# A change to a kernel

A Trainium2 kernel in raw Bass. Each change is traced through the code before it is run; then its result is given, and at the end why.

## The inputs

From the reference program:

~~~python
kernel_name = 'mk_xattn_ffn_d1_seqx_r2_1772a6'
~~~

The reference program's inputs, by name, type and shape:

~~~text
x: float32 [4, 2048, 512]
ctx_1024: float32 [4, 154, 512]
L0_xattn_Wq: float32 [1024, 512]
L0_xattn_Wk: float32 [512, 512]
L0_xattn_Wv: float32 [256, 512]
L0_xattn_Wo: float32 [512, 512]
L0_xattn_lam: float32 []
L0_xattn_g: float32 [512]
L0_ffn_ln1_g: float32 [512]
L0_ffn_ln1_b: float32 [512]
L0_ffn_w1: float32 [2048, 512]
L0_ffn_b1: float32 [2048]
L0_ffn_ln2_g: float32 [2048]
L0_ffn_ln2_b: float32 [2048]
L0_ffn_w2: float32 [512, 2048]
L0_ffn_b2: float32 [512]
~~~

## The kernel

This version passes the check below. Parts that the changes do not touch are left out, as marked.

~~~python
import math
from contextlib import ExitStack
import concourse.bass as bass
from concourse import mybir
F32 = mybir.dt.float32
F16 = mybir.dt.float16
ALU = mybir.AluOpType
ACT = mybir.ActivationFunctionType
AX = mybir.AxisListType
P = 128
D = 512
KD = D // P
BATCH, T, S = 4, 2048, 154
H, KV, DH = 16, 8, 32
HID = 2048
JH = HID // P
TB = 512
TT = TB // P
NBLK = BATCH * T // TB
BLK_PER_BATCH = T // TB
UNITS = 2 * H
KUNITS = 2 * KV
QM = UNITS * DH // P
# ... lines 24 to 29 left out
WSCALE = 256.0
ASCALE = 16.0
EPS = 1e-5
LAMBDA_INIT = 0.8 - 0.6 * math.exp(-0.3 * 12)
UPB = 3
TBLK = -(-UNITS // UPB)
NT = TT * TBLK
# ... lines 37 to 43 stand in the diff
    "q3 t30 t31 q4 ys r0 m0 yr q5 m1 q6 q7 yt m2 m3").split()]
MSHARE = [range(0, 8), range(8, 20), range(20, 32), range(32, NT)]
QLATE = 6
WCHUNK = 4
TFIRST = 1
TLAST = TFIRST + -(-NT // TSTEP) - 1
PAIR = 2 * UPT
QDMA = 3 * UPT * 16
def key_unit(slot):
    u = UPT * ORDER[slot // UPT] + slot % UPT
    return u // H * KV + (u % H) // (H // KV)
def maxima_beside(j):
    first = TSTEP * (j - TFIRST)
    return list(range(max(first, 0), max(min(first + TSTEP, NT), 0)))
def wait(eng, sem, c, per, k):
    if isinstance(c, int) and c * per + k <= 0:
        return
    eng.wait_ge(sem, c * per + k)
def build(nc, x, ctx, wq, wk, wv, wo, lam, g, ln1_g, ln1_b, w1, b1, ln2_g, ln2_b, w2, b2, out):
    x_blk = x.rearrange("b t d -> (b t) d").rearrange("(c s p) d -> c p s d", s=TT, p=P)
    out_blk = out.rearrange("b t d -> (b t) d").rearrange("(c s p) d -> c p s d", s=TT, p=P)
    k_store = nc.dram_tensor("k_store", (STKM, KUNITS, BATCH, SPAD), F16, kind="Internal").ap()
    v_store = nc.dram_tensor("v_store", (BATCH, P, KV * DH + QM // 2 * P), F32, kind="Internal").ap()
    VM = KV * DH
    with ExitStack() as es:
        def sb(name, shape, dt):
            return es.enter_context(nc.sbuf_tensor(name, shape, dt))
        def sem(name):
# ... lines 72 to 77 stand in the diff
        w1T, w2T = sb("w1T", [P, KD, HID], F16), sb("w2T", [P, JH, D], F16)
        ident, ident16 = sb("ident", [P, P], F32), sb("ident16", [P, P], F16)
        ones, ones_rest = sb("ones", [P, P], F32), sb("ones_rest", [P, P], F32)
        neghalf = sb("neghalf", [P, TT], F32)
# ... lines 82 to 88 left out
        wabs, wmean = sb("wabs", [P, 2, WCHUNK], F32), sb("wmean", [P, 2], F32)
        wtotal = sb("wtotal", [P, 2], F32)
        wscale, wstep = sb("wscale", [P, 2], F32), sb("wstep", [P, 2], F32)
        b1ln16 = sb("b1ln16", [P, KD, 2], F16)
        g2_row, out_const = sb("g2_row", [P, D], F32), sb("out_const", [P, D], F32)
        k_max, k_att = sb("k_max", [P, KUNITS, SPAD], F16), sb("k_att", [P, KUNITS, SPAD], F16)
        v_att = sb("v_att", [P, VM + QM // 2 * P], F32)
        stack_raw = sb("stack_raw", [P, UNITS * TB // 2], F32)
        stack = stack_raw[:].bitcast(F16).rearrange("p (u t) -> p u t", u=UNITS)
        ctxT = stack_raw[:, 0:KD * BATCH * S].rearrange("p (k b s) -> p k b s", k=KD, b=BATCH)
        o1 = KD * BATCH * S
# ... lines 100 to 106 stand in the diff
        w2n = arena[:, JH * D:2 * JH * D].rearrange("p (r h) -> p r h", r=KD)
        cut = [0]
        def part(words):
            cut[0] += words
            assert cut[0] <= 2 * HID * D // P
            return arena[:, cut[0] - words:cut[0]]
        x_in = part(TT * D).rearrange("p (s d) -> p s d", s=TT)
        q32 = part(2 * TB).rearrange("p (b t) -> p b t", b=2)
        xrows16 = part(KD * TB).bitcast(F16).rearrange("p (e k t) -> p e k t", e=2, k=KD)
        xhat = part(TT * D).rearrange("p (s d) -> p s d", s=TT)
        x_res = part(TT * D).rearrange("p (s d) -> p s d", s=TT)
        probs_words = 2 * 5 * TB
        probs_raw = part(probs_words)
        probs = probs_raw.rearrange("p (b n t) -> p b n t", b=2, n=5)
        gelu_t = probs_raw[:, 0:2 * TB].rearrange("p (b t) -> p b t", b=2)
        gsq_t = probs_raw[:, 2 * TB:4 * TB].rearrange("p (b t) -> p b t", b=2)
        gg16 = probs_raw[:, 4 * TB:7 * TB].bitcast(F16).rearrange("p (b e t) -> p b e t", b=3, e=2)
# ... lines 124 to 126 left out
        q16 = sb("q16", [P, 2, 2, TB], F16)
# ... lines 128 to 146 left out
        negmaxT = sb("negmaxT", [2 * UNITS, TB], F16)
        stats = sb("stats", [P, 2, TT, 6], F32)
        gate = sb("gate", [P, 1], F32)
        table = sb("table", [P, 2], F32)
        mv = sb("mv", [P, 2, TT, 2], F32)
        var = sb("var", [P, 4, TT], F32)
        rstd = sb("rstd", [P, 4, TT], F32)
# ... lines 154 to 156 left out
        s_ident0, s_ident, s_consts = sem("ident_zero"), sem("ident_ready"), sem("consts_ready")
        s_vec, s_vect, s_vecc = sem("vectors_loaded"), sem("vectors_transposed"), sem("vectors_copied")
        s_w = [sem(f"ffn_weights_loaded{n}") for n in range(2 * WCHUNK)]
        s_stage = [sem(f"stage_loaded{n}") for n in range(NSTG)]
        s_tile, s_tile_hi, s_tile_out = sem("tile_transposed"), sem("tile_hi"), sem("tile_out")
        s_gcol = sem("g_scaled")
        s_kv, s_k_hi, s_k_lo = sem("kv_product"), sem("k_hi"), sem("k_lo")
# ... lines 164 to 169 stand in the diff
        s_b1ln, s_l2, s_pick, s_lnrow, s_lncopy, s_spread, s_bias, s_rows = (sem(n) for n in (
            "b1ln_split", "ln2_split", "pick_ready", "ln2_product", "ln2_copied", "ln2_spread", "bias_ready", "rows_ready"))
        s_xin, s_xres, s_kmax, s_katt, s_vatt = (sem(n) for n in (
            "x_in_loaded", "x_res_loaded", "k_max_loaded", "k_att_loaded", "v_att_loaded"))
        s_st1, s_ag1, s_var1, s_rstd1, s_xhat1 = (sem(n) for n in (
            "ln1_stats", "ln1_aggr", "ln1_var", "ln1_rstd", "ln1_rows"))
        s_xt, s_xt_hi, s_xt_lo = sem("x_transposed"), sem("x_hi"), sem("x_lo")
        s_q, s_q_hi, s_q_lo = sem("q_product"), sem("q_hi"), sem("q_lo")
        s_pair_seen = sem("q_pair_seen")
        s_qst = [sem("even_pair_stacked"), sem("odd_pair_stacked")]
        s_t, s_tmax, s_nmhi, s_nmlo, s_nmt, s_nmc, s_nmst = (sem(n) for n in (
            "row_scores", "row_max", "negmax_hi", "negmax_lo", "negmax_transposed", "negmax_copied", "negmax_stacked"))
        s_s, s_p, s_pv, s_ol1, s_o2, s_ol2, s_inv, s_att = (sem(n) for n in (
            "scores", "probs", "values_done", "first_copied", "second_values_read", "second_read", "inverse_sum", "attn_ready"))
        s_q32, s_y, s_diff = sem("q_copied"), sem("ffn_out_read"), sem("attn_unscaled")
        s_att_hi, s_att_lo, s_sq, s_sqsum = sem("attn_hi"), sem("attn_lo"), sem("attn_square"), sem("attn_square_sum")
        s_rms, s_var2, s_rstd2, s_rsc = sem("rms_sum"), sem("rms_var"), sem("rms_rstd"), sem("rms_scaled")
        s_wo, s_mid, s_st2, s_ag2, s_var3, s_rstd3, s_xhat2 = (sem(n) for n in (
            "out_projected", "mid_ready", "ln2_stats", "ln2_aggr", "ln2_var", "ln2_rstd", "ln2_rows"))
        s_ht, s_ht_hi, s_ht_lo = sem("h_transposed"), sem("h_hi"), sem("h_lo")
        s_f1, s_gelu, s_gsq, s_gg_hi, s_gg_lo, s_acc = (sem(n) for n in (
            "hidden", "gelu", "gelu_square", "gelu_hi", "gelu_lo", "gelu_summed"))
        s_f2, s_sums, s_gln, s_rstd4, s_const, s_out, s_stored = (sem(n) for n in (
            "ffn_out", "gelu_sums", "gelu_ln_step", "gelu_rstd", "const_added", "out_ready", "out_stored"))
        s_gstep, s_gscaled, s_shift = sem("gelu_ln_small_step"), sem("gelu_ln_scaled"), sem("shift_added")
        tiles = [(ctx[b, r:r + n, :], n, "ctx", (b, r)) for b in range(BATCH) for r, n in ((0, P), (P, SR))]
        tiles += [(wk[r * P:(r + 1) * P, :], P, "wk", r) for r in range(D // P)]
        tiles += [(wv[r * P:(r + 1) * P, :], P, "wv", r) for r in range(VM // P)]
        tiles += [(wq[r * P:(r + 1) * P, :], P, "wq", r) for r in range(QM)]
        tiles += [(wo[r * P:(r + 1) * P, :], P, "wo", r) for r in range(KD)]
        N_KV_TILES = 2 * BATCH + D // P + VM // P
        KGRP = [(m, pair) for m in range(KUNITS * DH // P) for pair in range(BATCH // 2)]
        NTERN = 2 * JH
        NVEC = len(vec_src) + 2
        T_WQ, T_WO = N_KV_TILES, N_KV_TILES + QM
        TERN_BANK = (4, 6, 7)
        def keys_beside(n):
            return [g for g in range(len(KGRP)) if T_WQ + g // 2 == n]
        def values_beside(n):
            return [b for b in range(BATCH) if T_WQ + len(KGRP) // 2 + b == n]
        def ternary_out(copy, n):
            src = ps[:, TERN_BANK[n % 3], 0:TB // 2].bitcast(F16).rearrange("p (k r) -> p k r", k=KD)
            if n < JH:
# ... lines 213 to 218 stand in the diff
            r, q = divmod(n - JH, KD)
            return w2n[:, r, q * D:(q + 1) * D], 1
        block = es.enter_context(nc.Block())
        @block.sync
        def _(sp):
# ... lines 224 to 229 left out
            def setup():
                for n, (src, rows, _, _) in enumerate(tiles):
                    if n >= NSTG:
                        sp.wait_ge(s_tile, n - NSTG + 1)
                    sp.dma_start(stage[0:rows, n % NSTG, :], src).then_inc(s_stage[n % NSTG], 16)
                    if n == 3:
                        for at, (src, n_rows) in zip(vec_at, vec_src):
                            sp.dma_start(vec_rows[at:at + n_rows, :], src.rearrange("(k p) -> k p", p=P)).then_inc(s_vec, 16)
                        sp.dma_start(neglam[:], lam.rearrange("(a b) -> a b", a=1).broadcast_to([P, 1])).then_inc(s_vec, 16)
                        sp.dma_start(out_const[:], b2.rearrange("(a d) -> a d", a=1).broadcast_to([P, D])).then_inc(s_vec, 16)
                    c = n - WFIRST
                    if 0 <= c < WCHUNK:
                        sp.dma_start(w1n[:, c * JH // WCHUNK:(c + 1) * JH // WCHUNK, :], w1.rearrange(
                            "(c r p) d -> c p r d", p=P, c=WCHUNK)[c]).then_inc(s_w[c], 16)
                    elif WCHUNK <= c < 2 * WCHUNK:
                        r = c - WCHUNK
                        sp.dma_start(w2n[:, r, :], w2.rearrange("(r p) h -> r p h", p=P)[r]).then_inc(s_w[c], 16)
# ... lines 247 to 258 left out
                for half in range(2):
                    sp.wait_ge(s_kst[half], 16 * 3 * KUNITS // UPT // 2)
                    sp.wait_ge(s_vst[half], 16 * BATCH // 2)
# ... lines 262 to 267 left out
            def load_k_max(c, b):
                wait(sp, s_t, c, NT, 0)
                sp.dma_start(k_max[0:STKM], k_store[:, :, b, :]).then_inc(s_kmax, 16)
            def load_kv_att(c, b):
                wait(sp, s_pv, c, QM, 0)
# ... lines 273 to 277 left out
            def load_x_res(c):
                wait(sp, s_stored, c, 16 * TT, 0)
                sp.dma_start(x_res, x_blk[c]).then_inc(s_xres, 16)
            def stack_queries(c, p, before):
                wait(sp, s_q_lo, c, QM, 2 * p + 2)
                if before is not None:
                    sp.sem_inc(s_pair_seen, 1)
                    wait(sp, s_s, before, 2 * QM, 4 * p + 4)
# ... lines 286 to 295 left out
            def store(c):
                for tt in range(TT):
                    wait(sp, s_out, c, TT, tt + 1)
                    sp.dma_start(out_blk[c][:, tt, :], x_res[:, tt, :]).then_inc(s_stored, 16)
# ... lines 300 to 316 left out
            for p in range(QM // 2):
# ... lines 318 to 326 left out
        def _(pool):
            def setup():
                pool.memset(ident[:], 0.0).then_inc(s_ident0, 1)
                pool.wait_ge(s_ident0, 1)
                pool.affine_select(out=ident[:], in_=ident[:], compare_op=ALU.not_equal, fill=1.0, base=0,
# ... lines 332 to 340 stand in the diff
                pool.tensor_tensor(pair[:, n % 2, 1, :], q32[:, n % 2, :], pair[:, n % 2, 0, :],
                                   ALU.subtract).then_inc(s_q_lo, 1)
            def sum_squares(c, mp):
# ... lines 344 to 346 left out
                if mp == 1:
                    wait(pool, s_rms, c, 1, 0)
                    pool.tensor_tensor(sq_acc[:], attn_sq[:, 0, :], attn_sq[:, 1, :], ALU.add).then_inc(s_sqsum, 1)
                else:
                    wait(pool, s_sqsum, c, KD - 1, mp - 1)
                    pool.tensor_tensor(sq_acc[:], sq_acc[:], attn_sq[:, mp % 2, :], ALU.add).then_inc(s_sqsum, 1)
            def add_constant(c):
                wait(pool, s_xhat2, c, TT, TT)
                for tt in range(TT):
                    ins = pool.tensor_tensor(x_res[:, tt, :], x_res[:, tt, :], out_const[:], ALU.add)
                ins.then_inc(s_const, 1)
            def sum_gelu(c, j):
                wait(pool, s_gsq, c, JH, j + 1)
                if j == 1:
                    wait(pool, s_sums, c, 1, 0)
                    for e, src in ((0, gelu_t), (1, gsq_t)):
                        ins = pool.tensor_tensor(acc[:, e, :], src[:, 0, :], src[:, 1, :], ALU.add)
                else:
                    wait(pool, s_acc, c, JH - 1, j - 1)
                    for e, src in ((0, gelu_t), (1, gsq_t)):
                        ins = pool.tensor_tensor(acc[:, e, :], acc[:, e, :], src[:, j % 2, :], ALU.add)
                ins.then_inc(s_acc, 1)
            def iteration(i, ahead, ahead2):
                for what, n in STEPS:
                    if what == "q" and ahead:
                        q_lo(i + 1, n)
                    elif what == "a":
                        sum_squares(i, n)
                    elif what == "l" and n == 0 and ahead2:
                        power(0, s_var1, s_rstd1, i + 2)
# ... lines 377 to 383 stand in the diff
                add_constant(i)
                for j in range(1, JH):
                    sum_gelu(i, j)
                power(3, s_gln, s_rstd4, i)
# ... lines 388 to 394 left out
            for at, (what, n) in enumerate(PROLOGUE):
# ... lines 396 to 399 left out
                elif what == "xs":
# ... lines 401 to 411 left out
        def _(act):
            def setup():
                act.wait_ge(s_consts, 1)
                act.wait_ge(s_gcol, 1)
                for n, (_, rows, kind, at) in enumerate(tiles):
# ... lines 417 to 421 left out
                    elif kind in ("wk", "wv"):
                        dst = wkT if kind == "wk" else wvT
                        act.copy(dst[:, :, at * P:(at + 1) * P], bank).then_inc(s_tile_hi, 1)
                    elif kind == "wq":
                        act.mul(wqT_hi[:, :, at * P:(at + 1) * P], bank, WSCALE).then_inc(s_tile_hi, 1)
# ... lines 427 to 431 left out
                    for g in keys_beside(n):
# ... lines 433 to 435 left out
                            act.wait_ge(s_kst[m % 2], 16 * 3 * (m // 2))
                        if g == 0:
# ... lines 438 to 443 stand in the diff
                    act.copy(xrows16[:, 0, :, tt * P:(tt + 1) * P],
                             ps[:, tt, :].rearrange("p (k t) -> p k t", k=KD)).then_inc(s_xt_hi, 1)
            def q_hi(c, n):
                p = n // 2
                wait(act, s_q, c, QM, n + 1)
                if n >= 2:
                    wait(act, s_q_lo, c, QM, n - 1)
                if n % 2 == 0:
# ... lines 452 to 458 stand in the diff
                if gi % 2:
                    return
                wait(act, s_pv, c, QM, gi + 1)
                wait(act, s_ol2, c, KD, gi // 2)
                act.copy(o_first, ps[:, B_O, :])
                act.copy(l_first, ps[:, B_L, :]).then_inc(s_ol1, 1)
            def exponentials(c, gi):
                buf = gi % 2
                wait(act, s_s, c, 2 * QM, 2 * gi + 1)
                if gi >= 2:
                    wait(act, s_pv, c, QM, gi - 1)
                act.activation(probs[:, buf, 0:2, :], ps[:, 0:2, :], ACT.Exp).then_inc(s_p, 1)
                wait(act, s_s, c, 2 * QM, 2 * gi + 2)
                act.activation(probs[:, buf, 2:5, :], ps[:, 2:5, :], ACT.Exp).then_inc(s_p, 1)
            def attn_hi(c, mp):
                wait(act, s_att, c, KD, mp + 1)
                act.mul(attn16[:, 0, mp, :], attn[:, mp % 2, :], ASCALE).then_inc(s_att_hi, 1)
# ... lines 476 to 482 left out
            def h_hi(c, ahead):
                wait(act, s_ht, c, 1, 1)
                if ahead:
                    wait(act, s_qst[0], c + 1, QDMA * QM // 4, QDMA * QM // 4)
# ... lines 487 to 525 left out
            for what, n in PROLOGUE:
                if what == "t":
                    act.wait_ge(s_ternT, n + 1)
                    ternary_out(act.copy, n).then_inc(s_ternC, 1)
                elif what == "xt":
                    x_hi(0)
                elif what == "q":
                    if n == 0:
                        for half in range(2):
                            act.wait_ge(s_kst[half], 16 * 3 * KUNITS // UPT // 2)
# ... lines 536 to 544 left out
        def _(dve):
            def setup():
# ... lines 547 to 557 left out
                dve.tensor_scalar(pick[:, 1, :], pick[:, 0, :], -1.0, 1.0, ALU.mult, ALU.add).then_inc(s_pick, 1)
# ... lines 559 to 568 left out
                dve.tensor_scalar(neglam[:], neglam[:], -1.0, None, ALU.mult).then_inc(s_gcol, 1)
                for n, (_, rows, kind, at) in enumerate(tiles):
                    bank = ps[:, n % 4, :].rearrange("p (k r) -> p k r", k=KD)
                    if kind == "wq":
                        dve.wait_ge(s_tile_hi, n + 1)
                        cols = slice(at * P, (at + 1) * P)
                        dve.scalar_tensor_tensor(wqT_lo[:, :, cols], bank, WSCALE, wqT_hi[:, :, cols],
                                                 ALU.mult, ALU.subtract).then_inc(s_tile_out, 1)
                    elif kind == "wo":
                        dve.wait_ge(s_tile_hi, n + 1)
                        cols = slice(at * P, (at + 1) * P)
                        for k in range(KD):
                            ins = dve.scalar_tensor_tensor(woT_lo[:, k, cols], bank[:, k, :], g_col[:, k:k + 1],
                                                           woT_hi[:, k, cols], ALU.mult, ALU.subtract)
                        ins.then_inc(s_tile_out, 1)
                    for g in keys_beside(n):
                        m, pair = KGRP[g]
                        dve.wait_ge(s_k_hi, g + 1)
# ... lines 587 to 598 stand in the diff
                            dve.wait_ge(s_vst[b % 2], 16 * (b // 2))
                        bank = ps[:, 6 + b % 2, :]
                        dve.tensor_copy(v_new[:, b % 2, 0:VM], bank[:, 0:VM]).then_inc(s_vnew, 1)
                        for i in range(UPT):
                            rows = slice(DH * i, DH * i + SR)
                            src = bank[rows, VM:2 * VM].rearrange("p (m e d) -> p m e d", e=2, d=DH)[:, :, i // 2, :]
                            dst = v_new[rows, b % 2, VM:].rearrange("p (m e d) -> p m e d", e=UPT, d=DH)[:, :, i, :]
                            dve.tensor_copy(dst, src).then_inc(s_vnew, 1)
# ... lines 607 to 617 left out
                dve.tensor_reduce(wtotal[:], ps[:, 5, 0:2 * WCHUNK].rearrange("p (w c) -> p w c", w=2), AX.X,
                                  ALU.add).then_inc(s_scale, 1)
                dve.wait_ge(s_scale, 1)
                dve.tensor_scalar(wmean[:], wtotal[:], 1.0 / (HID * D), EPS, ALU.mult, ALU.max).then_inc(s_scale, 1)
# ... lines 622 to 625 left out
            def ternary(n):
                src, w = natural(n)
# ... lines 628 to 639 left out
            def ternary_vectors():
# ... lines 641 to 644 left out
                parts = bias_sums[:, 0, :].rearrange("p (j e) -> p j e", e=2)
                dve.wait_ge(s_bias, 2)
                dve.tensor_tensor(bias_sums[:, 1, 0:JH], parts[:, :, 0], parts[:, :, 1], ALU.add).then_inc(s_bias, 1)
                dve.wait_ge(s_bias, 3)
                dve.scalar_tensor_tensor(bias1, bias_sums[:, 1, 0:JH], wstep[:, 0:1], bias1, ALU.mult,
                                         ALU.add).then_inc(s_bias, 1)
                dve.wait_ge(s_spread, 1)
                dve.tensor_copy(g2_row[:], ps[:, 1, :]).then_inc(s_rows, 1)
                dve.scalar_tensor_tensor(out_const[:], ps[:, 2, :], wstep[:, 1:2], out_const[:], ALU.mult,
                                         ALU.add).then_inc(s_rows, 1)
            def ln1_stats(c):
# ... lines 656 to 665 left out
                dve.tensor_scalar(var[:, 0, :], mv[:, 0, :, 1], EPS, None, ALU.add).then_inc(s_var1, 1)
            def ln1_rows(c):
                wait(dve, s_rstd1, c, 1, 1)
                for tt in range(TT):
                    dve.tensor_scalar(x_in[:, tt, :], x_in[:, tt, :], mv[:, 0, tt, 0:1], rstd[:, 0, tt:tt + 1],
                                      ALU.subtract, ALU.mult).then_inc(s_xhat1, 1)
            def x_lo(c):
                for tt in range(TT):
                    wait(dve, s_xt_hi, c, TT, tt + 1)
                    cols = slice(tt * P, (tt + 1) * P)
                    dve.tensor_tensor(xrows16[:, 1, :, cols], ps[:, tt, :].rearrange("p (k t) -> p k t", k=KD),
                                      xrows16[:, 0, :, cols], ALU.subtract).then_inc(s_xt_lo, 1)
            def row_max(c, tb):
                b, tt = divmod(tb, TT)
                u0, u1 = UPB * b, min(UPB * b + UPB, UNITS)
                wait(dve, s_t, c, NT, tb + 1)
                dve.tensor_reduce(negmax[:, tt, u0:u1],
                                  ps[:, B_O + tb % 2, 0:(u1 - u0) * S].rearrange("p (u s) -> p u s", s=S),
                                  AX.X, ALU.max, negate=True).then_inc(s_tmax, 1)
            def split_maxima(c):
                wait(dve, s_tmax, c, NT, NT)
                wait(dve, s_nmt, c, 1, 0)
                dve.tensor_scalar(negmax16[:, :, 0, :], negmax[:], 1.0 / MSCALE, None, ALU.mult).then_inc(s_nmhi, 1)
                wait(dve, s_nmhi, c, 1, 1)
                dve.scalar_tensor_tensor(negmax16[:, :, 1, :], negmax[:], 1.0 / MSCALE, negmax16[:, :, 0, :],
                                         ALU.mult, ALU.subtract).then_inc(s_nmlo, 1)
            def copy_maxima(c):
                wait(dve, s_nmt, c, 1, 1)
                wait(dve, s_nmst, c, 32, 0)
                dve.tensor_copy(negmaxT[:], ps[0:2 * UNITS, B_O, 0:TB // 2].bitcast(F16)).then_inc(s_nmc, 1)
            def normalise(c, gi):
# ... lines 697 to 700 left out
                wait(dve, s_pv, c, QM, gi + 1)
                wait(dve, s_att, c, KD, mp)
                dve.tensor_tensor(cross_b, ps[:, B_O, :], l_first, ALU.mult).then_inc(s_o2, 1)
                dve.tensor_tensor(cross_a, ps[:, B_L, :], o_first, ALU.mult)
                dve.tensor_tensor(l_prod, ps[:, B_L, :], l_first, ALU.mult).then_inc(s_ol2, 1)
                wait(dve, s_ol2, c, KD, mp + 1)
                dve.scalar_tensor_tensor(cross_a, cross_b, neglam[:, 0:1], cross_a, ALU.mult, ALU.add).then_inc(s_diff, 1)
# ... lines 708 to 711 left out
                dve.tensor_tensor(attn[:, mp % 2, :], cross_a, l_prod, ALU.mult).then_inc(s_att, 1)
            def attn_lo(c, mp):
                wait(dve, s_att_hi, c, KD, mp + 1)
                dve.scalar_tensor_tensor(attn16[:, 1, mp, :], attn[:, mp % 2, :], ASCALE, attn16[:, 0, mp, :],
                                         ALU.mult, ALU.subtract).then_inc(s_att_lo, 1)
            def mid_rows(c):
                wait(dve, s_rms, c, 1, 1)
                dve.tensor_scalar(var[:, 1, :], ps[:, B_O, 0:TT], 1.0 / D, EPS, ALU.mult, ALU.add).then_inc(s_var2, 1)
                wait(dve, s_rstd2, c, 1, 1)
                dve.tensor_scalar(rms_scale[:], rstd[:, 1, :], (1.0 - LAMBDA_INIT) / (ASCALE * WSCALE), None,
# ... lines 722 to 744 stand in the diff
                for k in range(KD):
                    wait(dve, s_ht_hi, c, KD, k + 1)
                    dve.scalar_tensor_tensor(rows16[:, 1, k, :], ps[:, B_H + k, :], g1_col[:, k:k + 1],
                                             rows16[:, 0, k, :], ALU.mult, ALU.subtract).then_inc(s_ht_lo, 1)
            def gelu_lo(c, j):
                wait(dve, s_gg_hi, c, JH, j + 1)
                dve.scalar_tensor_tensor(gg16[:, j % 3, 1, :], gelu_t[:, j % 2, :], g2_col[:, j:j + 1],
                                         gg16[:, j % 3, 0, :], ALU.mult, ALU.subtract).then_inc(s_gg_lo, 1)
            def finish(c):
                G = 4
                wait(dve, s_sums, c, 1, 1)
                dve.tensor_scalar(mean_g[:], ps[:, B_H, 0:TT], 1.0 / HID, None, ALU.mult).then_inc(s_gstep, 1)
                wait(dve, s_gstep, c, G, 1)
                dve.tensor_tensor(meansq_g[:], mean_g[:], mean_g[:], ALU.mult).then_inc(s_gstep, 1)
                wait(dve, s_gstep, c, G, 2)
                dve.scalar_tensor_tensor(var_g[:], ps[:, B_H, TT:2 * TT], 1.0 / HID, meansq_g[:], ALU.mult,
                                         ALU.subtract).then_inc(s_gstep, 1)
                wait(dve, s_gstep, c, G, 3)
                dve.tensor_scalar(var[:, 3, :], var_g[:], EPS, None, ALU.add).then_inc(s_gln, 1)
                wait(dve, s_rstd4, c, 1, 1)
                dve.tensor_scalar(scale_g[:], rstd[:, 3, :], wstep[:, 1:2], None, ALU.mult).then_inc(s_gstep, 1)
                wait(dve, s_gstep, c, G, 4)
                dve.scalar_tensor_tensor(shift_g[:], mean_g[:], -1.0, scale_g[:], ALU.mult, ALU.mult).then_inc(s_gscaled, 1)
                wait(dve, s_const, c, 1, 1)
                wait(dve, s_f2, c, JH, JH)
                for tt in range(TT):
                    dve.scalar_tensor_tensor(x_res[:, tt, :], ps[:, tt, :], scale_g[:, tt:tt + 1], x_res[:, tt, :],
                                             ALU.mult, ALU.add).then_inc(s_y, 1)
                wait(dve, s_gscaled, c, 1, 1)
                for tt in range(TT):
                    wait(dve, s_y, c, TT, tt + 1)
                    dve.scalar_tensor_tensor(x_res[:, tt, :], g2_row[:], shift_g[:, tt:tt + 1], x_res[:, tt, :],
                                             ALU.mult, ALU.add).then_inc(s_out, 1)
# ... lines 778 to 824 left out
        def _(pe):
            def setup():
# ... lines 827 to 829 left out
                for n, (_, rows, kind, at) in enumerate(tiles):
                    pe.wait_ge(s_stage[n % NSTG], 16 * (n // NSTG + 1))
# ... lines 832 to 840 left out
                    for g in keys_beside(n):
                        m, pair = KGRP[g]
                        if g == 0:
                            pe.wait_ge(s_tile_hi, T_WQ - VM // P)
# ... lines 845 to 851 left out
                    for b in values_beside(n):
                        if b == 0:
                            pe.wait_ge(s_tile_hi, T_WQ)
# ... lines 855 to 859 left out
                        for i in range(UPT):
                            for k in range(KD):
# ... lines 862 to 868 stand in the diff
                pe.wait_ge(s_consts, 1)
                pe.wait_ge(s_vnew, 5 * BATCH)
                pe.wait_ge(s_tile_hi, len(tiles))
                pe.wait_ge(s_tile_out, sum(t[2] in ("wq", "wo") for t in tiles))
            def ternary(n):
                pe.wait_ge(s_tern[n % 2], n // 2 + 1)
                if n >= 3:
                    pe.wait_ge(s_ternC, n - 2)
                for k in range(KD):
                    ins = pe.transpose(ps[:, TERN_BANK[n % 3], 0:TB // 2].bitcast(F16)[:, k * P:(k + 1) * P],
                                       tern[:, n % 4, k * P:(k + 1) * P], ident16[:])
                ins.then_inc(s_ternT, 1)
            def ternary_vectors():
                pe.wait_ge(s_ternC, NTERN)
                pe.wait_ge(s_xt_lo, TT)
# ... lines 884 to 899 left out
            def split_product(dst, w_hi, w_lo, r_hi, r_lo, first, last):
                pe.matmul(dst, w_hi, r_hi, start=first, stop=False)
                pe.matmul(dst, w_hi, r_lo, start=False, stop=False)
                return pe.matmul(dst, w_lo, r_hi, start=False, stop=last)
# ... lines 904 to 908 left out
                        ins = pe.transpose(ps[:, tt, k * P:(k + 1) * P], x_in[:, tt, k * P:(k + 1) * P], ident[:])
                    ins.then_inc(s_xt, 1)
# ... lines 911 to 920 stand in the diff
                b, tt = divmod(tb, TT)
                u0, u1 = UPB * b, min(UPB * b + UPB, UNITS)
# ... lines 923 to 925 left out
                if tt == 0 and (b == 0 or p > (u0 - 1) // PAIR):
                    wait(pe, s_qst[p % 2], c, QDMA * QM // 4, QDMA * (p // 2 + 1))
                if tb >= 2:
                    wait(pe, s_tmax, c, NT, tb - 1)
# ... lines 930 to 939 left out
            def scores(c, gi):
                if gi == 0:
                    wait(pe, s_nmst, c, 32, 32)
                    wait(pe, s_katt, c, 16, 16)
                else:
                    wait(pe, s_p, c, 2 * QM, 2 * gi)
                for i in range(UPT):
                    u = UPT * gi + i
                    if gi == 0 and not (isinstance(c, int) and c == 0):
# ... lines 949 to 952 left out
                for i in range(UPT):
                    u = UPT * gi + i
# ... lines 955 to 961 stand in the diff
                    wait(pe, s_vatt, c, 16, 16)
                elif gi % 2:
                    wait(pe, s_ol1, c, KD, gi // 2 + 1)
                else:
                    wait(pe, s_o2, c, KD, gi // 2)
                for i in range(UPT):
                    kv = (UPT * m + i) // (H // KV)
                    pe.matmul(ps[DH * i:DH * i + DH, B_O, :], v_att[:, kv * DH:(kv + 1) * DH], probs[:, buf, i, :],
                              start=True, stop=False)
# ... lines 971 to 976 stand in the diff
            def rms_sums(c):
                wait(pe, s_sqsum, c, KD - 1, KD - 1)
# ... lines 979 to 982 left out
            def out_projection(c, tt, pairs):
                wait(pe, s_att_lo, c, KD, pairs[-1] + 1)
                cols = slice(tt * P, (tt + 1) * P)
                for k in pairs:
                    ins = split_product(ps[:, tt, :], attn16[:, 0, k, cols], attn16[:, 1, k, cols], woT_hi[:, k, :],
# ... lines 988 to 990 left out
            def h_transposes(c, ahead):
                if ahead:
                    wait(pe, s_q32, c + 1, QM, QM)
# ... lines 994 to 1024 left out
            def iteration(i, ahead, ahead2):
                for what, n in STEPS:
                    if what == "q" and ahead:
                        queries(i + 1, n)
# ... lines 1029 to 1035 stand in the diff
                out_projection(i, 1, (3,))
                rms_sums(i)
                out_projection(i, 2, (3,))
# ... lines 1039 to 1044 stand in the diff
                    wait(pe, s_mid, i, TT, TT)
                    x_transposes(i + 2)
                for j in range(JH):
                    beside = maxima_beside(j) if ahead else []
# ... lines 1049 to 1055 left out
                    if ahead and j == TLAST + 1:
# ... lines 1057 to 1061 left out
            for what, n in PROLOGUE:
                if what == "t":
                    ternary(n)
                elif what == "xt":
                    x_transposes(0)
# ... lines 1067 to 1076 stand in the diff
                    pe.wait_ge(s_bias, 4)
                    pe.wait_ge(s_rows, 2)
                    x_transposes(1)
# ... lines 1080 to 1104 left out
~~~

## The check

Each version is built for the chip and then run in the instruction-level simulator with its race detector on. The run must end, and the outputs must be finite and agree with the reference within bounds. A version can fail by a data race, a semaphore race, a deadlock, NaN or inf, wrong values, a read of memory that it has not written, or a refusal by the build. The simulator fills memory that was never written with NaN and refuses most reads of bytes that still belong to an earlier tile. The race detector takes semaphore waits and drains, with what follows from them, as order. Queue order serves between TensorE's matmuls and transposes, except in the row-tile case below; on another engine it does not order a compute instruction's write after an earlier compute instruction's read, whatever the distance. It also counts as data races, when nothing orders them, two engines on one PSUM bank and 32-partition quadrant, reads included; two matmuls from different row tiles of one tiling mode into one bank and quadrant; and two Pool instructions in which different Q7 cores both read or both write the same 16 partitions, the cores being counted from each operand's start partition. A wait on an engine's compute instruction covers its earlier compute instructions. Most reads of SBUF or PSUM bytes last written under another tensor's name are refused, padding included.

## Change 1, to the kernel above

~~~diff
--- before.py
+++ after.py
@@ -37,7 +37,7 @@
 TSTEP = 4
 ORDER = [m for p in range(QM // 2) for m in (p, p + QM // 2)]
 STEPS = [(w[0], int(w[1])) for w in (
-    "q0 s0 q1 s1 v0 s2 v1 s3 v2 q2 a0 s4 v3 l0 s5 v4 q3 l1 a1 s6 v5 q4 s7 v6 q5 a2 v7 a3").split()]
+    "q0 q1 s0 q2 s1 v0 s2 v1 s3 v2 a0 s4 v3 l0 s5 v4 q3 l1 a1 s6 v5 q4 s7 v6 q5 a2 v7 a3").split()]
 WFIRST = 13
 PROLOGUE = [(w.rstrip("0123456789"), int(w.lstrip("tqmrxys") or 0)) for w in (
     " ".join(f"t{n}" for n in range(18)) + " xs t18 t19 xr t20 t21 xt t22 t23 q0 t24 t25 q1 t26 t27 q2 t28 t29 "
@@ -72,6 +72,8 @@
             return es.enter_context(nc.semaphore(name))
         ps = es.enter_context(nc.psum_tensor("ps", [P, 8, 512], F32))
         B_SREST, B_Q, B_O, B_L = 4, 5, 6, 7
+        def query_bank(n):
+            return B_L if n in (1, QM - 1) else B_Q
         B_H = 4
         wqT_hi, wqT_lo = sb("wqT_hi", [P, KD, 2 * H * DH], F16), sb("wqT_lo", [P, KD, 2 * H * DH], F16)
         woT_hi, woT_lo = sb("woT_hi", [P, KD, D], F16), sb("woT_lo", [P, KD, D], F16)
@@ -100,7 +102,7 @@
         wkT = stack_raw[:, o1:o1 + KD * D].rearrange("p (k n) -> p k n", k=KD)
         wvT = stack_raw[:, o1 + KD * D:o1 + KD * (D + VM)].rearrange("p (k n) -> p k n", k=KD)
         o2 = o1 + KD * (D + VM)
-        NSTG = 4
+        NSTG = 5
         stage = stack_raw[:, o2:o2 + NSTG * D].rearrange("p (n d) -> p n d", n=NSTG)
         arena = sb("arena", [P, 2 * HID * D // P], F32)
         w1n = arena[:, 0:JH * D].rearrange("p (r d) -> p r d", r=JH)
@@ -164,6 +166,7 @@
         s_kst, s_vst = [sem("k_stored0"), sem("k_stored1")], [sem("v_stored0"), sem("v_stored1")]
         s_krst, s_vnew = sem("key_rows_stored"), sem("v_new")
         s_krows, s_v0 = sem("key_rows"), sem("v_cleared")
+        s_aabs = sem("abs_summed_by_scalar")
         s_abs, s_abssum, s_scale = sem("abs_summed"), sem("abs_total"), sem("scale_step")
         s_sign, s_ternT, s_ternC = sem("sign_ready"), sem("ternary_transposed"), sem("ternary_copied")
         s_tern = [sem("even_ternary_ready"), sem("odd_ternary_ready")]
@@ -213,6 +216,8 @@
                 return copy(w1T[:, :, n * P:(n + 1) * P], src)
             r, q = divmod(n - JH, KD)
             return copy(w2T[:, KD * q:KD * q + KD, r * P:(r + 1) * P], src)
+        def ffn_piece(g):
+            return arena[:, g * JH * D // WCHUNK:(g + 1) * JH * D // WCHUNK]
         def natural(n):
             if n < JH:
                 return w1n[:, n, :], 0
@@ -332,9 +337,11 @@
                                    pattern=[[-1, P]], channel_multiplier=1).then_inc(s_ident, 1)
                 pool.memset(neghalf[:], -0.5).then_inc(s_ident, 1)
                 pool.wait_ge(s_ident, 2)
-            def power(slot, ready, done, c):
-                wait(pool, ready, c, 1, 1)
-                pool.tensor_tensor(rstd[:, slot, :], var[:, slot, :], neghalf[:], ALU.pow).then_inc(done, 1)
+            def power(slot, ready, done, c, parts=1):
+                for n in range(parts):
+                    cols = slice(n * TT // parts, (n + 1) * TT // parts)
+                    wait(pool, ready, c, parts, n + 1)
+                    pool.tensor_tensor(rstd[:, slot, cols], var[:, slot, cols], neghalf[:, cols], ALU.pow).then_inc(done, 1)
             def q_lo(c, n):
                 wait(pool, s_q_hi, c, QM, n + 1)
                 pair = q_pair[n // 2 % 2]
@@ -377,7 +384,7 @@
                 power(1, s_var2, s_rstd2, i)
                 if ahead:
                     q_lo(i + 1, QLATE)
-                power(2, s_var3, s_rstd3, i)
+                power(2, s_var3, s_rstd3, i, 2)
                 if ahead:
                     for n in range(QLATE + 1, QM):
                         q_lo(i + 1, n)
@@ -438,6 +445,13 @@
                             act.wait_ge(s_v0, 1)
                         src = ps[:, 4 + g % 2, 0:2 * S].rearrange("p (b s) -> p b s", b=2)
                         act.copy(k16[:, m % 2, 0, 2 * pair:2 * pair + 2, 0:S], src).then_inc(s_k_hi, 1)
+                    if T_WQ <= n < T_WO and n % 2 == 0:
+                        g = n - T_WQ
+                        act.wait_ge(s_w[g], 16)
+                        if g:
+                            act.wait_ge(s_aabs, g // 2)
+                        act.activation(q16[:].rearrange("p a b t -> p (a b t)"), ffn_piece(g), ACT.Abs,
+                                       accum_out=wabs[:, g // WCHUNK, g % WCHUNK:g % WCHUNK + 1]).then_inc(s_aabs, 1)
             def x_hi(c):
                 for tt in range(TT):
                     wait(act, s_xt, c, TT, tt + 1)
@@ -452,7 +466,7 @@
                     wait(act, s_qst[p % 2], c, QDMA * QM // 4, QDMA * (p // 2))
                 if n == 0:
                     wait(act, s_f1, c - 1, JH, 0)
-                act.mul(q32[:, n % 2, :], ps[:, B_Q, :], 1.0 / WSCALE).then_inc(s_q32, 1)
+                act.mul(q32[:, n % 2, :], ps[:, query_bank(n), :], 1.0 / WSCALE).then_inc(s_q32, 1)
                 wait(act, s_q32, c, QM, n + 1)
                 act.copy(q_pair[p % 2][:, n % 2, 0, :], q32[:, n % 2, :]).then_inc(s_q_hi, 1)
             def copy_first(c, gi):
@@ -587,12 +601,11 @@
                         src = ps[:, 4 + g % 2, 0:2 * S].rearrange("p (b s) -> p b s", b=2)
                         dve.tensor_tensor(k16[:, m % 2, 1, 2 * pair:2 * pair + 2, 0:S], src,
                                           k16[:, m % 2, 0, 2 * pair:2 * pair + 2, 0:S], ALU.subtract).then_inc(s_k_lo, 1)
-                    if T_WQ <= n < T_WO:
+                    if T_WQ <= n < T_WO and n % 2:
                         g = n - T_WQ
                         dve.wait_ge(s_w[g], 16)
-                        src = w1n[:, g * JH // WCHUNK:(g + 1) * JH // WCHUNK, :] if g < WCHUNK else w2n[:, g - WCHUNK, :]
-                        dve.tensor_reduce(wabs[:, g // WCHUNK, g % WCHUNK:g % WCHUNK + 1], src,
-                                          AX.XY if g < WCHUNK else AX.X, ALU.add, apply_absolute_value=True).then_inc(s_abs, 1)
+                        dve.tensor_reduce(wabs[:, g // WCHUNK, g % WCHUNK:g % WCHUNK + 1], ffn_piece(g), AX.X, ALU.add,
+                                          apply_absolute_value=True).then_inc(s_abs, 1)
                     for b in values_beside(n):
                         dve.wait_ge(s_kv, len(KGRP) + b + 1)
                         if b >= 2:
@@ -722,23 +735,30 @@
                                   ALU.mult).then_inc(s_rsc, 1)
                 wait(dve, s_rsc, c, 1, 1)
                 wait(dve, s_xres, c, 16, 16)
-                for tt in range(TT + 1):
-                    if tt < TT:
+                def mid(half):
+                    for tt in (2 * half, 2 * half + 1):
                         wait(dve, s_wo, c, TT, tt + 1)
                         dve.scalar_tensor_tensor(x_res[:, tt, :], ps[:, tt, :], rms_scale[:, tt:tt + 1],
                                                  x_res[:, tt, :], ALU.mult, ALU.add).then_inc(s_mid, 1)
-                    if tt > 0:
-                        wait(dve, s_mid, c, TT, tt)
-                        dve.bn_stats(stats[:, 1, tt - 1, :], x_res[:, tt - 1, :]).then_inc(s_st2, 1)
-                wait(dve, s_st2, c, TT, TT)
-                dve.memset(gate[:], 0.0)
-                for tt in range(TT):
-                    ins = dve.bn_aggr(mv[:, 1, tt, :], stats[:, 1, tt, :])
-                ins.then_inc(s_ag2, 1)
-                wait(dve, s_ag2, c, 1, 1)
-                dve.tensor_scalar(var[:, 2, :], mv[:, 1, :, 1], 1.0 + EPS, EPS * EPS, ALU.mult, ALU.add).then_inc(s_var3, 1)
-                wait(dve, s_rstd3, c, 1, 1)
-                for tt in range(TT):
+                def variances(half):
+                    tts = slice(2 * half, 2 * half + 2)
+                    for tt in (2 * half, 2 * half + 1):
+                        wait(dve, s_mid, c, TT, tt + 1)
+                        dve.bn_stats(stats[:, 1, tt, :], x_res[:, tt, :]).then_inc(s_st2, 1)
+                    wait(dve, s_st2, c, TT, 2 * half + 2)
+                    dve.memset(gate[:], 0.0)
+                    for tt in (2 * half, 2 * half + 1):
+                        ins = dve.bn_aggr(mv[:, 1, tt, :], stats[:, 1, tt, :])
+                    ins.then_inc(s_ag2, 1)
+                    wait(dve, s_ag2, c, 2, half + 1)
+                    dve.tensor_scalar(var[:, 2, tts], mv[:, 1, tts, 1], 1.0 + EPS, EPS * EPS, ALU.mult,
+                                      ALU.add).then_inc(s_var3, 1)
+                mid(0)
+                variances(0)
+                mid(1)
+                variances(1)
+                for tt in range(TT):
+                    wait(dve, s_rstd3, c, 2, tt // 2 + 1)
                     dve.tensor_scalar(xhat[:, tt, :], x_res[:, tt, :], mv[:, 1, tt, 0:1], rstd[:, 2, tt:tt + 1],
                                       ALU.subtract, ALU.mult).then_inc(s_xhat2, 1)
             def h_lo(c):
@@ -862,7 +882,8 @@
                                 ins = pe.matmul(bank[DH * i:DH * i + SR, VM:2 * VM], ctxT[:, k, b, P:S], wvT[:, k, :],
                                                 start=(k == 0), stop=(k == KD - 1))
                         ins.then_inc(s_kv, 1)
-                pe.wait_ge(s_abs, 2 * WCHUNK)
+                pe.wait_ge(s_abs, WCHUNK)
+                pe.wait_ge(s_aabs, WCHUNK)
                 pe.wait_ge(s_k_lo, len(KGRP))
                 pe.matmul(ps[:, 5, 0:2 * WCHUNK], ones[:], wabs[:].rearrange("p w c -> p (w c)"), start=True,
                           stop=True).then_inc(s_abssum, 1)
@@ -911,10 +932,13 @@
             def queries(c, n):
                 m = ORDER[n]
                 wait(pe, s_xt_lo, c, TT, TT)
-                wait(pe, s_q32, c, QM, n)
+                if n == 1:
+                    wait(pe, s_tmax, c, NT, 0)
+                elif n < QM - 1:
+                    wait(pe, s_q32, c, QM, {0: -1, 2: 1}.get(n, n))
                 for k in range(KD):
                     cols = slice(m * P, (m + 1) * P)
-                    ins = split_product(ps[:, B_Q, :], wqT_hi[:, k, cols], wqT_lo[:, k, cols], xrows16[:, 0, k, :],
+                    ins = split_product(ps[:, query_bank(n), :], wqT_hi[:, k, cols], wqT_lo[:, k, cols], xrows16[:, 0, k, :],
                                         xrows16[:, 1, k, :], k == 0, k == KD - 1)
                 ins.then_inc(s_q, 1)
             def row_scores(c, tb):
@@ -955,7 +979,7 @@
                     ins = pe.matmul(ps[DH * i:DH * i + DH, B_SREST, :], k_att[0:STKM, key_unit(u), P:SPAD],
                                     stack[0:STKM, u, :], start=True, stop=True)
                 ins.then_inc(s_s, 1)
-            def values(c, gi):
+            def values(c, gi, ahead):
                 m, buf = ORDER[gi] % (QM // 2), gi % 2
                 wait(pe, s_p, c, 2 * QM, 2 * gi + 2)
                 if gi == 0:
@@ -971,6 +995,8 @@
                 pe.matmul(ps[:, B_O, :], v_att[:, VM + m * P:VM + (m + 1) * P], probs[:, buf, 4, :], start=False, stop=True)
                 if gi % 2 == 0 and gi > 0:
                     wait(pe, s_ol2, c, KD, gi // 2)
+                if gi == 0 and ahead:
+                    wait(pe, s_q32, c + 1, QM, 2)
                 for i in range(UPT):
                     pe.matmul(ps[DH * i:DH * i + DH, B_L, :], ones[:, 0:DH], probs[:, buf, i, :], start=True, stop=False)
                 pe.matmul(ps[:, B_L, :], ones_rest[:], probs[:, buf, 4, :], start=False, stop=True).then_inc(s_pv, 1)
@@ -1029,7 +1055,7 @@
                     elif what == "s":
                         scores(i, n)
                     elif what == "v":
-                        values(i, n)
+                        values(i, n, ahead)
                 for tt in range(TT):
                     out_projection(i, tt, (0, 1, 2))
                 out_projection(i, 0, (3,))
@@ -1039,6 +1065,8 @@
                 out_projection(i, 3, (3,))
                 if ahead:
                     for n in range(QLATE, QM):
+                        if n == QM - 1:
+                            wait(pe, s_ol2, i, KD, KD)
                         queries(i + 1, n)
                 h_transposes(i, ahead)
                 if ahead2:
@@ -1067,10 +1095,14 @@
                 elif what == "q":
                     if n == 0:
                         pe.wait_ge(s_scale, 1)
+                    if n == QM - 1:
+                        pe.wait_ge(s_tmax, MSHARE[1][-1] + 1)
                     queries(0, n)
                 elif what == "r":
                     ternary_vectors()
                 elif what == "m":
+                    if n == 2:
+                        pe.wait_ge(s_q32, QM)
                     for tb in MSHARE[n]:
                         row_scores(0, tb)
                 elif what == "yt":
~~~

### Trace

1. Hunks in order.
- STEPS: q1 and q2 of the next block move earlier, around s0.
- `query_bank`: n = 1 and 7 go to PSUM bank 7 (B_L), the others stay in bank 5.
- `NSTG` 4 → 5: stage slots in stack_raw.
- `s_aabs`, `ffn_piece`: a new semaphore and an arena view.
- `power(..., parts)`: slot 2 is done in two halves of rstd/var.
- Scalar engine: Abs pieces for even g, with `q16` as scratch and `wabs` as accumulator. `q_hi` reads `query_bank(n)`.
- Vector engine: only odd g is reduced. `mid_rows` is split into halves (s_st2, s_ag2, s_var3, s_rstd3).
- TensorE: `s_abs` and `s_aabs` waits. `queries` gets new waits. `values` waits s_q32 at gi 0. A wait on s_ol2 precedes q7. The prologue gets waits before q7 and m2.

2. Space for the stage. ctxT takes 4*4*154 = 2464 words, wkT 2048 and wvT 1024, so o2 = 5536. Five slots end at 5536 + 2560 = 8096, below 32*512/2 = 8192. Tile 5 reuses slot 0 after `sp.wait_ge(s_tile, n - NSTG + 1)` = 1, which is tile 0 transposed. TensorE waits `16 * (n // NSTG + 1)` = 32 on s_stage[0]. With 26 tiles the last is n = 25, slot 0, waiting s_tile 21 and then 96. These agree.

3. Abs sums. T_WQ = 14 and T_WO = 22, so g runs 0..7. The scalar engine takes 0, 2, 4, 6 and the Vector engine 1, 3, 5, 7. Each piece is 16*512/4 = 2048 words; g = 4 starts at 8192 = JH*D, the first w2n row. The scratch q16 holds 2*2*512 = 2048 elements, so the shapes match. Does anything order successive scratch writes? `act.wait_ge(s_aabs, g // 2)` gives 1, 2, 3 for g = 2, 4, 6. The accumulator is F32. The readers wait on both semaphores at 4 before the `ones` matmul, and each receives four increments. Weight chunk g is issued at tile 13 + g, before tile 14 + g, so no cycle arises. The later q_hi write to q16 follows s_q, which follows TensorE's s_aabs wait.

4. LN halves. Vector increments per block: s_mid 4, s_st2 4, s_ag2 2, s_var3 2. Pool increments s_rstd3 twice. For block 0 the waits are s_st2 2 then 4, s_ag2 1 then 2, s_var3 1 then 2, and s_rstd3 1, 1, 2, 2. For block 1 s_rstd3 gives 3, 3, 4, 4. Could half 1's `var[:, 2, 2:4]` write meet Pool's read of half 0? The columns are 0:2 against 2:4, disjoint. The second `gate` memset follows the s_ag2 wait, which covers the first memset. `mid(1)` needs s_wo 3 and 4, and TensorE reaches those projections without waiting on s_var3. No cycle appears.

5. Steady state, block 0 with ahead, c = 1. q0 waits s_q32 7, so q6 of block 0 has left bank 5. q1 waits s_tmax 44, so every row_max read of bank 7 is done. q2 waits s_q32 9, so bank 5's q0 has been read. q3..q6 wait 11..14, each covering the previous bank 5 read. q7 waits `s_ol2` 4, which covers `l_prod`, the last reader of bank 7. h_transposes waits s_q32 16, covering q7. `values` at gi 0 waits s_q32 10, covering q1 before `ps[..., B_L, :]` is written. On the scalar queue the order q_hi0, q_hi1, exp0, q_hi2, exp1 matches TensorE's order if the scalar engine follows STEPS; its loop is left out.

6. Prologue, where c = 0. The order is `t22 t23 q0 t24 t25 q1 t26 t27 q2`. Ternary transposes use `TERN_BANK = (4, 6, 7)` by n % 3: t23 → 7, t24 → 4, t25 → 6, t26 → 7. q1 now also writes bank 7. What holds q1 behind the copy of t23 out of bank 7?
- `if n == 1: wait(pe, s_tmax, c, NT, 0)` computes 0*44 + 0 = 0, and `wait` returns without waiting.
- The old line waited `s_q32` 1, which came from q_hi(0), after the t23 copy on the scalar queue. That wait is gone.
- t25 waits `s_ternC` 25 - 2 = 23, covering copies 0..22. The copy of t23 makes the count 24.
- s_xt_lo 4 belongs to xt, before t22.
So the q1 matmuls into bank 7 are unordered with the scalar read of t23 in bank 7.

7. The other side: what holds t26 behind q_hi(1)'s read of bank 7? `ternary(26)` waits s_tern[0] ≥ 14 and s_ternC ≥ 24. The 24th increment is the t23 copy, which precedes q_hi(0) and q_hi(1) on the scalar queue. TensorE thus has no printed wait between q1 and t26 that needs q_hi(1). q_hi(1) waits only for s_q 2 before reading, and that fires just before t26's transposes enter the queue. The Vector engine's `ternary` body is partly left out. It produces `tern` slot n % 4, and no printed line ties it to s_q32. The old layout held because q1 sat in bank 5, outside TERN_BANK, and q2 waited s_q32 2.

8. Does queue order on TensorE help? It orders q1 and t26 as writes, but not the scalar engine's read between them. The Trainium skill's page on PSUM says a TensorE write and a ScalarE access on one bank and quadrant at once is a collision, and asks for semaphore guards by bank. Both operands cover all 128 partitions, so all quadrants meet.

9. Remaining prologue places. q7 waits s_tmax 20, so row maxima 0..19 have left bank 7. m2 waits s_q32 8, so q7 has been read before tb = 20, 21 use banks 6 and 7. q2 at s_q32 1 covers q0 in bank 5, and q3 waits 3. These are closed; only q1 among the ternaries is open. No wait has an unreachable value, so a hang is not met first.

10. Weighing. Two unordered pairs exist on bank 7 in the prologue: the t23 copy against q1, and q_hi(1)'s read against t26. The second has no ordering path in any printed line. It could also spoil q values, but the race detector would report it first. The forecast is a data race on PSUM bank 7 between TensorE and the scalar engine. The left-out part of the Vector engine's `ternary` is a residual doubt.

Verdict before the run: it fails with a data race (chance of passing: 4 in 100).

### Result

The version failed with a data race.

~~~text
PsumBankConflict: PSUM bank conflict (core 0): PE WRITE(ps) and the earlier Activation READ(ps) both use PSUM bank 7, partitions 0-31, and nothing orders them: the earlier instruction is Activation instruction #78 and engine PE is only synchronized with Activation instructions through #77.
Prior Instruction I-1254 : ACT TensorCopy wait:S[ternary_transposed]>=24 out=[dt.float16@w2T_set+6272:[[8192, 128], [512, 4], [1, 128]]] in=[dt.float16@ps_set+7168:[[8192, 128], [1, 512]]]  update:S[ternary_copied]++1
Current Instruction I-4471 :  PE Matmult wait:S[x_lo]>=4 out=[dt.float32@ps_set+3584:[[4096, 128], [1, 512]]] in=[dt.float16@arena_set+6144:[[32768, 128], [1, 512]], dt.float16@wqT_hi_set+512:[[4096, 128], [1, 128]]] start_tensor_calc=True stop_tensor_calc=False tile_size=(128, 128) tile_position=(0, 0) 
~~~

## Trying a fix

Steps 6 and 7 found it: I-1254 is the t23 copy (`ternary_transposed`>=24), I-4471 writes `ps` at 3584 = 7*512, q1's bank 7. Prologue q1 needs `s_ternC` 24, and t26 needs `s_q32` 2. These waits keep `query_bank`.

~~~diff
--- before.py
+++ after.py
@@ -1090,4 +1090,6 @@
             for what, n in PROLOGUE:
                 if what == "t":
+                    if n == 26:
+                        pe.wait_ge(s_q32, 2)
                     ternary(n)
                 elif what == "xt":
@@ -1096,4 +1098,6 @@
                     if n == 0:
                         pe.wait_ge(s_scale, 1)
+                    if n == 1:
+                        pe.wait_ge(s_ternC, 24)
                     if n == QM - 1:
                         pe.wait_ge(s_tmax, MSHARE[1][-1] + 1)
~~~

Count 24 on `s_ternC` includes the t23 copy, and count 2 on `s_q32` comes from the `act.mul` that reads q1. Both sides of bank 7 are then ordered. The scalar engine reaches each increment from work TensorE queued earlier, so no cycle arises: q1 precedes t26 on TensorE and t25's copy precedes `q_hi` 1. The later bank 7 uses look closed; a fault in left-out lines that this one hid is the remaining risk. Chance of passing: 87 in 100.

The patched version passed the check.

The run confirms that the two waits together close the fault. It does not test either wait alone, and the patched version was not run on a chip. The patch cures the fault and keeps `query_bank`. It forbids two overlaps on bank 7 in the prologue that the change had let in: query 1 with the t23 copy, and t26's transposes with the read of query 1. In the code before the change, the `s_q32` wait of query 1 already kept it behind the t23 copy. The literals 24 and 26 must be revised if `PROLOGUE` or `TERN_BANK` changes.

## Why change 1 failed

The deciding rule is that two engines on one PSUM bank and quadrant need a semaphore order between them, and queue order on TensorE supplies none against the scalar engine. Before the change query 1 wrote bank 5, outside `TERN_BANK`, and its `s_q32` wait stood there too. The Trainium skill's PSUM page calls such an overlap `PSUM_COLLISION`, with wrong reads. A chip has no guard here, though whether the two overlap depends on timing (not run).

The trace in hindsight. The forecast was right. Step 6 decided it, with the zero `s_tmax` wait and the `s_ternC` count. The failing run settles the first pair. Step 7's second pair is likely but was not reported: the `s_ternC` wait of ternary 26 is met by a copy earlier on the scalar queue than `q_hi(1)`. The patched version guards both pairs and passes, so no run shows the second wait to be needed. Step 3's ordering of the later `q16` reuse leaned on left-out lines that bind the query pair buffers, and step 5 on the scalar engine's left-out loop. Step 10's doubt over the Vector `ternary` body did not rescue the first pair.

To carry over. When a product moves to another PSUM bank and its wait is replaced, list every other user of that bank in the prologue too, and evaluate the new wait at block 0, where `c * per + k` may be zero and vanish.
